# A change to a kernel

A Trainium2 kernel in raw Bass. Each change is traced through the code before it is run; then its result is given, and at the end why.

## The inputs

From the reference program:

~~~python
kernel_name = 'mk_macaron_d1_jaxref_r4_24a286'
~~~

The reference program's inputs, by name, type and shape:

~~~text
L0_attn_x: float32 [2, 2048, 256]
L0_attn_Wq: float32 [256, 256]
L0_attn_bq: float32 [256]
L0_attn_Wk: float32 [256, 256]
L0_attn_bk: float32 [256]
L0_attn_Wv: float32 [256, 256]
L0_attn_bv: float32 [256]
L0_attn_Wo: float32 [256, 256]
L0_attn_bo: float32 [256]
L0_ffn_gate_w: float32 [16, 256]
L0_ffn_Wg: float32 [16, 512, 256]
L0_ffn_Wu: float32 [16, 512, 256]
L0_ffn_Wd: float32 [16, 256, 512]
L0_ffn_Ws_g: float32 [512, 256]
L0_ffn_Ws_u: float32 [512, 256]
L0_ffn_Ws_d: float32 [256, 512]
~~~

## The kernel

This version passes the check below. Parts that the changes do not touch are left out, as marked.

~~~python
from contextlib import ExitStack
import numpy as np
B, S, D = 2, 2048, 256
N = B * S
P = 128
NT = N // P
TPB = S // P
NQ = NT // 4
E, F = 16, 512
CAP = S * 2 // E
H, HD = 16, 16
VW = HD + 1
DC = D // P
FC = F // P
ROW = D + E
WQ = 16
EPS = 1e-5
SAFE_NORMS = 14000.0
XQ_AT = 100 * 1024
EARLY = 2
# ... lines 21 to 26 stand in the diff
TURNED = 16
NBITS = 30
ROWS_RING = 4
def by_quad_of(a):
    return a.rearrange("(q t p) d -> q p t d", t=4, p=P)
def nc_at(nc):
    return nc.sbuf_base + -nc.sbuf_base % 32
class Signal:
    def __init__(self, sem, by):
        self.sem, self.by, self.base, self.total = sem, by, 0, 0
# ... lines 37 to 39 left out
    def done(self, ins):
        self.part(ins, self.by)
# ... lines 42 to 44 left out
    def at(self, n):
        return self.sem, self.base + int(n * self.by)
# ... lines 47 to 49 left out
class Steps:
    def __init__(self, sem, names):
        self.sem, self.names, self.K = sem, names, len(names)
        self.at = {n: k for k, n in enumerate(names)}
        assert len(self.at) == self.K
# ... lines 55 to 63 left out
    def done(self, ins, name):
        assert self.names[self.next] == name, (self.names[self.next], name)
        self.next = (self.next + 1) % self.K
        ins.then_inc(self.sem, 1)
    def skip(self, eng, i, names):
# ... lines 69 to 72 left out
        for n in names:
            assert self.names[self.next] == n, (self.names[self.next], n)
# ... lines 75 to 87 left out
        self.mode, self.S, self.V, self.P, self.free = None, 0, 0, 0, 0
        self.exps, self.scored, self.valued, self.masked = [], [], [], []
        self.ended, self.begin = {}, None
        self.before, self.step = None, None
# ... lines 92 to 96 left out
        o.mode, o.S, o.V, o.P, o.free = self.mode, self.S, self.V, self.P, self.free
        o.exps, o.scored, o.valued, o.masked = list(self.exps), list(self.scored), list(self.valued), list(self.masked)
        o.ended = dict(self.ended)
        o.before, o.step = self, step
        return o
class Planner:
    EXP, EXP_ENDS, SCORED, VALUED, FREED = 0.905, 1.03, 0.21, 0.1, 0.08
    DRAIN, KEYS, SCORES, ROWS, VALUES, PIECE = 0.114, 0.12, 0.213, 0.026, 0.427, 0.78
    COPY, ADD, MASK, MASK_IN, MASK_OUT = 3.0, 1.5, 0.65, 0.1, 0.8
    WAITING, LATE, WIDTH, RUN = 0.6, 2.0, 100, 3
# ... lines 107 to 109 left out
        self.NU, self.NI = len(frees), len(source)
# ... lines 111 to 124 left out
        u, at = o.S, o.pe
# ... lines 126 to 142 left out
        at = max(o.pe, o.exps[self.source[i]] + self.FREED)
# ... lines 144 to 159 left out
    def piece(self, o):
# ... lines 161 to 170 left out
        n.pe, n.mode, n.P, n.free = max(o.pe + self.DRAIN, o.bank[j % 2]) + self.PIECE, "P", k + 1, w
# ... lines 172 to 175 left out
    def plan(self):
# ... lines 177 to 180 left out
        for w in range(self.NU - self.ring):
            reached = {}
            for o in level:
                o = self.scores(o)
                for _ in range(self.RUN + 1):
                    if o is None:
                        break
                    for c in (o, self.piece(o)):
                        if c is not None:
                            late = c.act + self.EXP * (w + 4 - len(c.exps)) + self.WAITING * self.waiting(c)
# ... lines 191 to 214 left out
        while o.before is not None:
            steps.append(o.step)
# ... lines 217 to 223 left out
class Program:
# ... lines 225 to 242 left out
    def region(self, st, name, size):
        at = self.nc.sbuf_base + -self.nc.sbuf_base % 32
        st.sb(name, [P, size // 4])
        assert self.nc.sbuf_base == at + size
        return lambda n_, shape, dt, off=0: self.nc.alloc_sbuf_tensor_at(
            f"{name}_{n_}_{self.nc.next_id()}", shape, dt, offset=at + off)
    def settle(self, eng):
        eng.sem_inc(self.settled, 1)
    def scope(self):
# ... lines 252 to 254 left out
        st.sb = lambda name, shape, dt=self.f32: st.enter_context(nc.sbuf_tensor(tag + name, shape, dt))
        st.ps = lambda name, shape, dt=self.f32: st.enter_context(nc.psum_tensor(tag + name, shape, dt))
        st.sem = lambda name: st.enter_context(nc.semaphore(tag + name))
# ... lines 258 to 269 left out
    def load_constants(self, st):
        nc, ALU = self.nc, self.ALU
        self.ident = st.sb("ident", [P, P])
# ... lines 273 to 285 left out
        self.powers = st.sb("powers", [P, NBITS])
        self.gate = st.sb("gate", [P, DC, 7 * 2 * E], self.f32r)
        self.eps = st.sb("eps", [P, 1])
        self.token_of = st.sb("token_of", [P, TPB, E], self.f16)
        self.lead = st.sb("lead", [P, 2, 4])
# ... lines 291 to 296 stand in the diff
        self.lead_x = [nc.alloc_sbuf_tensor_at(f"lead_x{q}", [P, 4, D], self.f32, offset=self.stage_at + LEAD_AT + 2 * DC * 3 * D * 4 + q * 4 * D * 4)
                       for q in range(2)]
        self.qkv_raw = nc.alloc_sbuf_tensor_at("qkv_raw", [P, DC, 3 * D], self.f32, offset=QKV_AT)
        with self.scope() as t, nc.Block() as blk:
            raw, gate = t.sb("raw", [P, 2 * P]), t.sb("gate_raw", [P, DC, E])
            s_in, s_id, s_gate, s_cast = self.own.sem("in"), self.own.sem("ident_in"), self.own.sem("gate_in"), self.own.sem("cast")
            @blk.sync
            def _(sp):
# ... lines 305 to 307 left out
                sp.dma_start(self.ident[:, :], self.ins["c_ident"]).then_inc(s_id, 16)
# ... lines 309 to 316 left out
            def _(dve):
# ... lines 318 to 330 left out
                for tt in range(TPB):
                    dve.tensor_scalar(self.token_of[:, tt, :], self.place.to_broadcast([P, E]), float(tt * P), None, ALU.add)
                dve.wait_ge(s_cast, 2)
                dve.tensor_tensor(self.gate[:, :, at + E:at + 2 * E], gate[:, :, :], self.gate[:, :, at:at + E].bitcast(self.f32),
                                  ALU.subtract).then_inc(s_cast, 1)
                dve.wait_ge(s_cast, 3)
    def ffn(self, x, out, first=0, ready=0, lead=False):
        nc, ALU, ACT, AX, bass = self.nc, self.ALU, self.ACT, self.AX, self.bass
        f32, f32r, bf16 = self.f32, self.f32r, self.bf16
        J, NI, W = NQ, NQ + E, 4 * P
        KN = 6
        with self.scope() as t, nc.Block() as blk:
            KB = 1024
            region = lambda name, size: self.region(t, name, size)
            base = nc.sbuf_base + -nc.sbuf_base % 32
# ... lines 346 to 357 stand in the diff
            xq_all = hidden_at("xq", [P, J, 4, D], f32)
            gl, hf = t.sb("gl", [P, 2, W]), t.sb("hf", [P, 2, W])
            eo = t.sb("eo", [P, 2, 4, D])
            xr = t.sb("xr", [P, 2, 4, ROW])
            wt = t.sb("wt", [P, 2, 4])
# ... lines 363 to 370 left out
            pGU = t.ps("pGU", [P, 4, W])
            pD = t.ps("pD", [P, 2, 2, D])
            pX, pC = t.ps("pX", [P, W]), t.ps("pC", [P, W])
# ... lines 374 to 376 left out
            lgT = spare[:, 1, NT * E:NT * E + W]
            pL = lambda b: pD[:, b, :, :].rearrange("p r d -> p (r d)")
            by_tile = lambda b: (pX, pC)[b][:, :].rearrange("p (t h e) -> p t e h", h=2, e=E)
            pT = lambda q, c: pGU[:, 2 * (q % 2) + c, :]
# ... lines 381 to 383 left out
            ring = lambda q: (q - ready + AHEAD if ready else q) % KN
            kept = [sum(ring(q) == k for q in range(ready, J)) for k in range(KN)]
            def xq(q):
                return held(q) if ready else (self.first_x if q < first else xq_all)[:, q, :, :]
            def xn(q):
                if q < ready:
                    return self.xn_ahead[:, q, :, :] if q < AHEAD else held(q)
                return xn_all[:, ring(q), :, :]
            def row(q, j, cols):
                if q == APART and q < ready:
# ... lines 394 to 409 left out
            s_LT, s_L, s_turned, s_T, s_G, s_U, s_D, s_tot, s_rpe = (sig("pe_" + n_) for n_ in
                ("LT", "L", "rows", "T", "G", "U", "D", "tot", "route"))
            s_std, s_xn, s_xh, s_ex, s_gelu, s_hh, s_wh = (sig("act_" + n_) for n_ in
                ("std", "xn", "xh", "ex", "gelu", "hh", "wh"))
            s_st6, s_mv, s_rstd, s_shift, s_xl, s_soft, s_rowed, s_mul, s_hl, s_ev, s_wl, s_wt, s_dif, s_cnt, s_v, s_go, s_hot, s_idx = (
# ... lines 415 to 622 left out
            def _(t_):
                def turn_x(q):
                    if q >= ready:
                        t_.wait_ge(*s_xn.at(q - ready + 1))
                    elif q < AHEAD:
                        t_.wait_ge(*self.s_ahead.at(q + 1))
                    else:
                        t_.wait_ge(*self.s_norm.at(q + 1))
                    s_xh.wait(t_, 2 * (q - 1))
                    s_xl.wait(t_, 2 * (q - 1))
# ... lines 633 to 636 left out
                def logits(q):
                    t_.wait_ge(*s_xl.at(2 * (q + 1)))
                    b, r = q // 4, q % 4
                    for c in range(DC):
                        for h in range(2):
                            m = t_.matmul(pL(b), self.gate[:, c, (3 - r) * 2 * E:(3 - r) * 2 * E + P], XT[h][:, q, c, :],
                                          start=(r, c, h) == (0, 0, 0), stop=(r, c, h) == (3, DC - 1, 1))
                    s_L.done(m)
                def turn_logits(b):
                    t_.wait_ge(*s_lgT.at(b + 1))
                    for j in range(4):
                        m = t_.transpose((pX, pC)[b][:, j * P:(j + 1) * P], lgT[:, j * P:(j + 1) * P], self.ident[:, :])
# ... lines 649 to 657 left out
                def gu(s, f, hook={}):
                    i = s - 1
                    n, k, col = 4 * i + f, slot(i), column(i)
                    if f == 0:
                        s_xl.wait(t_, 2 * max(i + 1, J))
# ... lines 663 to 666 left out
                    for w, (ps, user, by) in enumerate(((pG, s_gelu, s_G), (pU, s_mul, s_U))):
                        user.wait(t_, n - 1)
                        for c in range(DC):
                            cols = slice(f * P, (f + 1) * P)
                            m = self.product3(t_, ps(f % 2), weight(k, w, 0)[:, c, cols], weight(k, w, 1)[:, c, cols],
                                              XT[0][:, col, c, :], XT[1][:, col, c, :], c == 0, c == DC - 1)
# ... lines 673 to 711 left out
                def turn(item, c):
                    if c == 0:
                        s_rows[item % 2].wait(t_, (item - J) // 2 + 1)
                    if item > J:
                        s_xl.wait(t_, 2 * (item - 1) + c + 1)
                    for q in range(4):
# ... lines 718 to 724 stand in the diff
                    if q == J - 1:
                        turn_logits(0)
                for s in range(1, J + 1):
                    gu(s, 0, {(0, 1): "a"} if s > 1 else {(0, 0): "l"})
                    gu(s, 1, {(0, 1): "b"} if s > 1 else {})
                    if s == 1:
                        t_.wait_ge(*s_soft.at(B))
                        for j in range(4):
                            m = t_.transpose(pX[:, j * P:(j + 1) * P], scores[:, j, :, :, :].rearrange("p b t e -> p (b t e)"),
                                             self.ident[:, :])
# ... lines 735 to 766 left out
            def _(a):
                def deviation(q):
                    n = q - ready
                    a.wait_ge(*s_mv.at(n + 1))
                    s_rstd.wait(a, n - 1)
                    s_std.done(a.activation(std[:, n % 2, :], mv[:, n % 2, :, 1], ACT.Sqrt, bias=self.eps[:, :]))
                def normalize(q):
                    n = q - ready
                    a.wait_ge(*s_shift.at(n + 1))
                    if ready:
                        s_LT.wait(a, ring(q) + 1 if ring(q) < AHEAD else 0)
                    elif q >= KN:
                        s_stored[q % KN].wait(a, 1)
                        s_LT.wait(a, q - KN + 1)
                    for j in range(4):
                        m = a.activation(xn(q)[:, j, :], xq(q)[:, j, :], ACT.Identity, bias=shift[:, n % 2, j:j + 1],
                                         scale=rstd[:, n % 2, j:j + 1])
                    s_xn.done(m)
                def columns(q):
                    a.wait_ge(*s_LT.at(q + 1))
                    for c in range(DC):
                        s_xh.done(a.activation(XT[0][:, q, c, :], pT(q, c), ACT.Copy))
                def gathered(item):
                    s_U.wait(a, 4 * (item - 1))
                    for c in range(DC):
                        s_T.wait(a, 2 * (item - J) + c + 1)
                        s_xh.done(a.activation(XT[0][:, column(item), c, :], turned(c), ACT.Copy))
                def logits_out(b):
                    a.wait_ge(*s_L.at((J // B) * (b + 1)))
                    s_lg.wait(a, b)
                    s_lgT.done(a.activation(lgT, pL(b), ACT.Copy))
# ... lines 798 to 801 left out
                def hidden(s, f):
# ... lines 803 to 810 left out
                    s_hh.done(a.activation(hT[0][:, i % 2, f, :], hf[:, f % 2, :], ACT.Copy))
                def split(item, w):
                    s_raw[w].wait(a, item - J + 2)
                    if item == J:
                        a.wait_ge(*s_LT.at(J))
                        for k in range(KN):
                            s_stored[k].wait(a, kept[k])
                    elif w < 2:
                        s_U.wait(a, 4 * (item - 1))
                    else:
                        s_D.wait(a, 2 * (item - 1))
                    split_hi(a, slot(item), w)
                if ready:
                    for q in range(ready, J):
# ... lines 825 to 833 stand in the diff
                else:
                    deviation(0)
                    for q in range(J + 1):
                        if q < J:
                            normalize(q)
                        if q + 1 < J:
                            deviation(q + 1)
                        if q >= 1:
                            columns(q - 1)
# ... lines 843 to 850 left out
                a.wait_ge(*s_xn.at(J - ready))
# ... lines 852 to 866 left out
                if lead:
# ... lines 868 to 870 left out
                    s_wh.done(a.activation(self.lead_w[0][:, :, :], self.qkv_raw[:, :, :], ACT.Copy))
# ... lines 872 to 874 left out
            def _(v):
                def statistics(q):
                    n = q - ready
                    if not ready:
                        v.wait_ge(*s_x[q].at(1))
                    s_mv.wait(v, n - 1)
                    for j in range(4):
                        m = v.bn_stats(st6[:, n % 2, j, :], xq(q)[:, j, :])
                    s_st6.done(m)
                    v.wait_ge(*s_st6.at(n + 1))
                    s_std.wait(v, n - 1)
                    s_shift.wait(v, n - 1)
                    self.settle(v)
                    for j in range(4):
                        m = v.bn_aggr(mv[:, n % 2, j, :], st6[:, n % 2, j, :])
                    s_mv.done(m)
                def scale(q):
                    n = q - ready
                    v.wait_ge(*s_std.at(n + 1))
                    s_xn.wait(v, n - 1)
                    s_rstd.done(v.reciprocal(rstd[:, n % 2, :], std[:, n % 2, :]))
                    v.wait_ge(*s_rstd.at(n + 1))
                    s_shift.done(v.scalar_tensor_tensor(shift[:, n % 2, :], mv[:, n % 2, :, 0], -1.0, rstd[:, n % 2, :],
                                                        ALU.mult, ALU.mult))
                def low_columns(q):
                    for c in range(DC):
                        v.wait_ge(*s_xh.at(2 * q + c + 1))
                        s_xl.done(v.tensor_tensor(XT[1][:, q, c, :], pT(q, c), XT[0][:, q, c, :].bitcast(f32), ALU.subtract))
                def softmax_in(b):
                    ts = slice(b * TPB, (b + 1) * TPB)
                    v.wait_ge(*s_lg.at(b + 1))
                    link(v, v.tensor_reduce(lg[:, ts, :], by_tile(b), AX.X, ALU.add))
                    link(v, v.tensor_reduce(mx[:, ts], lg[:, ts, :], AX.X, ALU.max))
                    s_dif.done(v.tensor_tensor(dif[:, ts, :], lg[:, ts, :], mx[:, ts].unsqueeze(2).to_broadcast([P, TPB, E]),
                                               ALU.subtract))
                def softmax_out(b):
# ... lines 911 to 913 left out
                    link(v, v.tensor_reduce(mx[:, ts], ex[:, ts, :], AX.X, ALU.add))
# ... lines 915 to 924 left out
                def side(s, h):
                    n = search.get((s, h))
                    if n is not None:
# ... lines 928 to 931 left out
                        with nc.allow_low_precision(reason="counts up to 512"):
                            s_cnt.done(v.tensor_scalar(ge[:, :], rows[:, :, :].rearrange("p j k -> p (j k)"), cand[:, :].bitcast(f32),
                                                       None, ALU.is_ge, ALU.add, accum_out=cnt[:, :]))
                        if n + 1 < NBITS:
                            link(v, v.tensor_tensor(either[:, :], cand[:, :], self.bits[:, n + 1:n + 2], ALU.bitwise_or))
                    elif hooks.index((s, h)) == NBITS if (s, h) in hooks else False:
# ... lines 938 to 947 left out
                def low(s, f):
                    i = s - 1
                    v.wait_ge(*s_hh.at(4 * i + f + 1))
                    s_hl.done(v.tensor_tensor(hT[1][:, i % 2, f, :], hf[:, f % 2, :], hT[0][:, i % 2, f, :].bitcast(f32), ALU.subtract))
                def gathered(item):
                    for c in range(DC):
                        v.wait_ge(*s_xh.at(2 * item + c + 1))
                        s_xl.done(v.tensor_tensor(XT[1][:, column(item), c, :], turned(c),
                                                  XT[0][:, column(item), c, :].bitcast(f32), ALU.subtract))
                def evacuate(s, h):
# ... lines 958 to 967 left out
                    for r in range(2):
                        q = 2 * h + r
                        if d < J:
                            m = v.scalar_tensor_tensor(eo[:, k, q, :], pD[:, h, r, :], 0.5, eo[:, k, q, :], ALU.mult, ALU.add)
# ... lines 972 to 983 left out
                    s_ev.wait(v, 2 * (item - 1))
                    col = xr[:, item % 2, :, :].rearrange("p q w -> p w q")[:, D + item - J:D + item - J + 1, :]
                    s_wt.done(v.tensor_copy(wt[:, item % 2, :].unsqueeze(1), col))
                def split(item, w):
                    s_wh.wait(v, 3 * (item - J + (0 if ready else 1)) + w + 1)
                    split_lo(v, slot(item), w, s_wl)
                if ready:
# ... lines 991 to 998 stand in the diff
                        self.s_out[k].wait(v, 2)
                    v.wait_ge(*self.s_table.at(READY + 1))
                else:
                    for q in range(J + 3):
                        if q < J:
                            statistics(q)
                        if q >= 3:
                            low_columns(q - 3)
                        if q < J:
                            scale(q)
# ... lines 1009 to 1100 left out
            def _(g):
# ... lines 1102 to 1147 left out
                for q in range(ready, J):
                    g.wait_ge(*s_xn.at(q - ready + 1))
# ... lines 1150 to 1175 left out
    def projections(self, st, x):
        nc, ALU, ACT, bass, AX = self.nc, self.ALU, self.ACT, self.bass, self.AX
        f32, f32r, bf16, sig = self.f32, self.f32r, self.bf16, self.counter
        J, W, KS = NQ, 4 * P, ROWS_RING
        with self.scope() as t, nc.Block() as blk:
# ... lines 1181 to 1211 left out
            s_std, s_xn, s_xh, s_sq, s_hi, s_ve = (sig("proj_act_" + n_) for n_ in ("std", "xn", "xh", "sq", "hi", "v"))
            s_set, s_st6, s_mv, s_rstd, s_shift, s_xl, s_turn, s_norm, s_top, s_flag = (
# ... lines 1214 to 1257 left out
            def _(t_):
                def turn(q):
                    t_.wait_ge(*s_xn.at(q + 1))
                    for c in range(DC):
                        s_xl.wait(t_, 2 * (q - 1) + c + 1)
# ... lines 1263 to 1265 left out
                def rows(n):
                    q, k = n // 4, n % 4
                    t_.wait_ge(*s_xl.at(2 * (q + 1)))
# ... lines 1269 to 1274 left out
                def first_rows():
                    cols = slice(0, P)
                    for c in range(DC):
                        t_.wait_ge(*s_xh.at(c + 1))
                        for h in range(2):
                            t_.matmul(pQ[:, 0, :], w[h][:, c, cols], xT[0][:, 0, c, :], start=(c, h) == (0, 0), stop=False)
                    for c in range(DC):
                        t_.wait_ge(*s_xl.at(c + 1))
# ... lines 1283 to 1325 left out
            def _(a):
                def deviation(q):
                    a.wait_ge(*s_mv.at(q))
                    s_rstd.wait(a, q - 2)
                    s_std.done(a.activation(std[:, q % 2, :], mv[:, q % 2, :, 1], ACT.Sqrt, bias=self.eps[:, :]))
                def normalize(q):
                    s_shift.wait(a, q)
                    s_T.wait(a, 2 * (q - 1))
                    for j in range(4):
                        m = a.activation(xn[:, q % 2, j, :], xq(q)[:, j, :], ACT.Identity, bias=shift_of(q)[:, j:j + 1],
                                         scale=rstd_of(q)[:, j:j + 1])
                        if q == 0 and j < 3:
                            s_n0.done(m)
                    s_xn.done(m)
                def columns(q):
                    s_V.wait(a, 2 * (q - 1))
                    for c in range(DC):
                        a.wait_ge(*s_T.at(2 * q + c + 1))
                        s_xh.done(a.activation(xT[0][:, q % 2, c, :], pX[:, c, :], ACT.Copy))
# ... lines 1345 to 1383 left out
            def _(v):
                def statistics(q):
                    if q == 1:
                        v.wait_ge(*s_x1.at(0))
                    else:
                        s_x[q % 3].wait(v, q // 3 + (q % 3 == 2))
                    s_mv.wait(v, q - 2)
                    for j in range(4):
                        m = v.bn_stats(st6[:, q % 2, j, :], xq(q)[:, j, :])
                    s_st6.done(m)
                    v.wait_ge(*s_st6.at(q))
                    s_std.wait(v, q - 2)
                    s_shift.wait(v, q - 2)
                    self.settle(v)
                    for j in range(4):
                        m = v.bn_aggr(mv[:, q % 2, j, :], st6[:, q % 2, j, :])
                    s_mv.done(m)
                def scale(q):
                    v.wait_ge(*s_std.at(q))
                    s_xn.wait(v, q - 1)
                    s_rstd.done(v.reciprocal(rstd[:, q % 2, :], std[:, q % 2, :]))
                    v.wait_ge(*s_rstd.at(q))
                    s_shift.done(v.scalar_tensor_tensor(shift[:, q % 2, :], mv[:, q % 2, :, 0], -1.0, rstd[:, q % 2, :],
                                                        ALU.mult, ALU.mult))
                def low_columns(q):
                    for c in range(DC):
                        v.wait_ge(*s_xh.at(2 * q + c + 1))
                        s_xl.done(v.tensor_tensor(xT[1][:, q % 2, c, :], pX[:, c, :], xT[0][:, q % 2, c, :].bitcast(f32), ALU.subtract))
                def rotate(n):
# ... lines 1413 to 1415 left out
                    if n < 4 * (S // W):
                        v.wait_ge(*(s_trig[1].at(S // W - 1) if q else s_trig[0].at(1)))
# ... lines 1418 to 1491 left out
    def exact_shift(self):
# ... lines 1493 to 1495 left out
        with self.scope() as t, nc.Block() as blk:
# ... lines 1497 to 1499 left out
            ident = t.sb("ident", [P, P], self.bf16)
            mx = t.sb("mx", [P, TPB])
            halves = t.sb("halves", [TPB, 2, P], self.f32r)
            pS = t.ps("pS", [P, S])
# ... lines 1504 to 1509 left out
            s_mask, s_ident, s_again = self.own.sem("mask"), self.own.sem("ident"), self.own.sem("again")
# ... lines 1511 to 1520 left out
            def _(sp):
                def run(sp):
                    for n in range(ROWS_RING):
                        self.s_rows[n].wait(sp, self.stored(2 * NQ, n))
# ... lines 1525 to 1548 left out
            def _(v):
                def run(v):
                    v.tensor_copy(ident[:, :], self.ident[:, :]).then_inc(s_ident, 1)
# ... lines 1552 to 1590 left out
    def load_head(self, sp, g, hh, cols, loaded):
        k, pair, base = g % 2, hh // 2, 64 * (hh % 2)
        if hh == 0:
            for n in range(ROWS_RING):
                self.s_rows[n].wait(sp, self.stored(2 * NQ // B if g < 4 else 2 * NQ, n))
# ... lines 1596 to 1603 left out
        at = 64 * (hh % 2) + 3 * HD
# ... lines 1605 to 1607 left out
    def attention(self, x, out):
        nc, ALU, ACT, bass = self.nc, self.ALU, self.ACT, self.bass
        f32, f32r, sig = self.f32, self.f32r, self.counter
# ... lines 1611 to 1615 left out
        RING = 3
        with self.scope() as t, nc.Block() as blk:
# ... lines 1618 to 1633 left out
            pS = t.ps("pS", [P, RING, 2, 512])
# ... lines 1635 to 1641 left out
            for p in range(2 * len(whole)):
                units.append(("pair", p, None))
# ... lines 1644 to 1646 left out
            NU = len(units)
# ... lines 1648 to 1654 left out
            items, known, masks = [], [], []
            for j, (g, qb) in enumerate(blocks):
# ... lines 1657 to 1659 left out
                for u, m, what, s in mine:
                    items.append((j, what, s))
                    known.append(u + 2 * m)
                    if m:
                        masks.append((u, j, what, s))
            masks.sort(key=lambda a_: (a_[0], a_[3] if a_[2] == "cut" else 0))
            mask_no = {m[1:]: n for n, m in enumerate(masks)}
            item_no = {i_: n for n, i_ in enumerate(items)}
            final = {j: max(n for n, i_ in enumerate(items) if i_[0] == j) for j in range(len(blocks))}
            first = {j: min(n for n, i_ in enumerate(items) if i_[0] == j) for j in range(len(blocks))}
# ... lines 1670 to 1673 left out
            source = [unit_of[2 * s + 1] if what == "whole" else source_of(j, s) for j, what, s in items]
            share = [1.0 if what == "whole" else (4 - s) / 4 for j, what, s in items]
            mask_of = [mask_no.get(i_) for i_ in items]
# ... lines 1677 to 1679 left out
            slot, split_at, piece_at, piece_behind = Planner(RING, source, share, mask_of, [m[0] for m in masks], frees,
                                               {n: j for j, n in first.items()}, {n: j for j, n in final.items()},
                                               pieces, [last_of(m, c) for m, c, r in pieces]).plan()
            NW = slot[-1] + 1
            late = pieces[len(piece_at):]
# ... lines 1685 to 1688 left out
            done_at = {mc[0]: w for w, mc in piece_at.items() if mc[1:] == (1, 1)}
# ... lines 1690 to 1695 left out
            heads_at = {over[g - 2] - RING: g for g in range(2, NG)}
# ... lines 1697 to 1707 left out
            table_at_of = {m: w for w, m in table_at.items()}
            bias_at = {}
            for m in range(2 * QB):
                behind = [w + 2 for w, mc in split_at.items() if mc == (m - 1, 0)]
                bias_at[quiet(max([BIASED, *behind] + ([table_at_of[m - QB] + TURNED] if m >= QB else [])), 2)] = m
            assert all(w < next(s_ for s_, mc in split_at.items() if mc == (m, 0)) for w, m in bias_at.items())
# ... lines 1714 to 1720 stand in the diff
            s_ln, self.s_norm = sig("attn_dve_ln"), sig("attn_dve_norm")
            s_ones = sig("attn_dve_ones")
            table = by_quad_of(self.table[:, 0:D])
            s_S, s_O, s_piece = (sig("attn_pe_" + n_) for n_ in ("S", "O", "piece"))
            s_exp = sig("attn_act_exp")
# ... lines 1726 to 1733 left out
            def _(sp):
# ... lines 1735 to 1748 left out
                for n in range(ROWS_RING):
                    self.s_rows[n].wait(sp, self.stored(2 * NQ, n))
                for m in range(4):
                    residual(m)
                def heads(g):
                    sp.wait_ge(*s_S.at(over[g - 2] + 1))
# ... lines 1755 to 1767 left out
                for w in range(NW):
# ... lines 1769 to 1774 left out
                    if w == ahead_at:
                        sp.wait_ge(*s_S.at(over[NG - 2] + 1))
                        for q in range(AHEAD):
                            self.s_ahead.done(sp.dma_start(self.xn_ahead[:, q, :, :], table[q]))
# ... lines 1779 to 1781 left out
            def _(t_):
# ... lines 1783 to 1787 left out
                def here(j, h):
                    g = blocks[j][0]
                    if (g, h) not in arrived:
                        arrived.add((g, h))
                        self.s_ld[g % 2][h].wait(t_, g // 2 + 1)
                    if (g, blocks[j][1]) == (0, QB // 2) and "rest" not in arrived:
                        arrived.add("rest")
                        t_.wait_ge(*self.s_rest.at(1))
                def scores(u):
                    kind, a_, b_ = units[u]
                    s_exp.wait(t_, u - RING + 1)
                    to = pS[:, u % RING, :, :]
# ... lines 1800 to 1813 left out
                    s_S.done(m)
                def values(n):
                    j, what, s = items[n]
                    g, qb = blocks[j]
                    if what == "whole":
                        kt, off, wd = whole[s][1], 0, 512
                        t_.wait_ge(*s_exp.at(unit_of[2 * s + 1] + 1))
                        from_ = lambda e: pr[:, (4 * s + e) % (4 * NR), :]
                    else:
                        kt, off, wd = 4 * qb + s, P * s, 512 - P * s
                        s_exp.wait(t_, source_of(j, s) + 1)
                        from_ = lambda e: (prs[:, j % 2, e, 0:384], prs[:, j % 2, 4 + e % 2, 256 * (e // 2):256 * (e // 2) + 256],
                                           prs[:, j % 2, e, 384:512])[s - 1]
                    if items[n] in mask_no:
                        t_.wait_ge(*s_mask.at(mask_no[items[n]] + 1))
                    if n == first[j]:
                        assert off == 0
                        s_copy.wait(t_, j - 1)
                        s_free.wait(t_, max([place[p] + 1 for p, i in piece_behind.items() if i % 2 == j % 2 and i < j], default=0))
# ... lines 1833 to 1836 left out
                    s_O.done(m)
                def project(m_, c, r):
# ... lines 1839 to 1841 left out
                    if (m_, c, r) in late:
                        t_.wait_ge(*s_exp.at(NU))
                        to = at_end(m_, c, r)
# ... lines 1845 to 1853 left out
                for u in range(RING):
                    scores(u)
                n = 0
                for w in range(NW):
                    if w + RING < NU:
                        scores(w + RING)
                    while n < len(items) and slot[n] == w:
                        values(n)
                        n += 1
# ... lines 1863 to 1868 stand in the diff
            def _(a):
                for u, (kind, a_, b_) in enumerate(units):
                    a.wait_ge(*s_S.at(u + 1))
                    if kind == "pair":
                        s = a_ // 2
                        if s >= NR:
                            s_O.wait(a, item_no[whole[s - NR][0], "whole", s - NR] + 1)
                        at = 2 * (a_ % (2 * NR))
                        to = pr[:, at:at + 2, :]
                    else:
                        if a_ >= 2:
# ... lines 1880 to 1885 stand in the diff
                    g.wait_ge(*s_exp.at(u + 1))
                    self.settle(g)
                    if what == "whole":
                        blk_ = pr[:, (4 * s) % (4 * NR):(4 * s) % (4 * NR) + 4, 0:P]
                    elif s == 2:
# ... lines 1891 to 1893 left out
                    s_mask.done(g.affine_select(out=blk_, in_=blk_, compare_op=ALU.is_ge, fill=0.0, base=0,
                                                pattern=[[0, GH], [1, P]], channel_multiplier=-1))
            @blk.vector
            def _(v):
                blocks_of = lambda a_: a_.rearrange("p (k d) -> p k d", d=2 * HD)
                flat = lambda a_: a_.rearrange("p k d -> p (k d)")
                def turn(j, part=slice(0, 512)):
                    v.wait_ge(*s_O.at(final[j] + 1))
                    s_y.wait(v, j)
                    s_copy.done(v.transpose(tO[:, part], pO[:, j % 2, part]))
                def heads_of(j, part=slice(0, 16), again=0):
                    g, qb = blocks[j]
                    c = (g % GB) // 2
                    if j == 0:
                        for k in range(ROWS_RING):
                            self.s_rows[k].wait(v, self.stored(2 * NQ, k))
# ... lines 1910 to 1917 left out
                def split(m, c, part=slice(0, 512), again=0):
# ... lines 1919 to 1926 left out
                    s_yT.done(v.tensor_scalar(yT[0][:, part], yq[:, part], bias_v[:, c:c + 1], None, ALU.add))
                    v.wait_ge(*s_yT.at(2 * k + 1 + 2 * again))
                    s_yT.done(v.scalar_tensor_tensor(yT[1][:, part], yq[:, part], bias_v[:, c:c + 1], yT[0][:, part].bitcast(f32),
                                                     ALU.add, ALU.subtract))
                def with_bias(m):
                    s_xin[m % 4].wait(v, m // 4 + 1)
                    v.wait_ge(*s_b.at(2))
                    s_xb.done(v.tensor_tensor(mine_of(m), mine_of(m), bias[:, :].unsqueeze(1).to_broadcast([P, 4, D]), ALU.add))
                def add(m, c, r):
                    v.wait_ge(*s_xb.at(m + 1))
                    if c == 1:
                        v.wait_ge(*s_free.at(place[m, 0, 1] + 1))
                    v.wait_ge(*s_piece.at(place[m, c, r] + 1))
                    two = acc[:, 4 * (m % QB) + 2 * r:4 * (m % QB) + 2 * r + 2, :]
                    from_ = at_end(m, c, r) if (m, c, r) in late else pO[:, piece_behind[m, c, r] % 2, :]
                    s_free.done(v.tensor_tensor(two, from_.rearrange("p (t d) -> p t d", d=D), two, ALU.add))
# ... lines 1943 to 1947 left out
                def statistics(m):
                    v.wait_ge(*s_free.at(place[m, 1, 1] + 1))
                    for j in range(4):
                        i = v.bn_stats(st6[:, j, :], mine_of(m)[:, j, :])
                    link(i)
                    self.settle(v)
                    for j in range(4):
                        i = v.bn_aggr(mv[:, j, :], st6[:, j, :])
                    link(i)
                def inverse_root():
                    link(v.tensor_scalar(var[:, :], mv[:, :, 1], EPS, None, ALU.add))
                    link(v.tensor_scalar(half_var[:, :], var[:, :], -0.5, None, ALU.mult))
                    link(v.tensor_scalar(seed[:, :], var[:, :].bitcast(self.i32), 1, None, ALU.logical_shift_right))
                    link(v.tensor_scalar(root[:, :].bitcast(self.i32), seed[:, :], -1.0, float(0x5f3759df), ALU.mult, ALU.add))
                    for _ in range(4):
                        link(v.tensor_tensor(square[:, :], root[:, :], root[:, :], ALU.mult))
                        link(v.tensor_tensor(square[:, :], square[:, :], half_var[:, :], ALU.mult))
                        link(v.scalar_tensor_tensor(root[:, :], square[:, :], 1.5, root[:, :], ALU.add, ALU.mult))
                    link(v.scalar_tensor_tensor(shift[:, :], mv[:, :, 0], -1.0, root[:, :], ALU.mult, ALU.mult))
                def normalize(m):
                    if m != APART:
                        s_out[m % 4].wait(v, m // 4 + 1)
                    for j in range(4):
                        i = v.tensor_scalar(rows_of(m, j), mine_of(m)[:, j, :], root[:, j:j + 1], shift[:, j:j + 1], ALU.mult, ALU.add)
                    self.s_norm.done(i)
                s_ones.done(v.memset(sk[:, 1, :, :].bitcast(f32), 1.0))
                for n in range(NW):
                    if n in stats_at:
                        statistics(stats_at[n])
                    if n in root_at:
                        inverse_root()
                    if n in norm_at:
                        normalize(norm_at[n])
                    if n == 60:
# ... lines 1982 to 1984 left out
                        s_wh.done(v.tensor_tensor(wo[1][:, :, :], raw[:, :, :], wo[0][:, :, :].bitcast(f32), ALU.subtract))
# ... lines 1986 to 1988 left out
                    if n in piece_at:
                        add(*piece_at[n])
# ... lines 1991 to 1994 left out
                for m, c in quads:
                    if (m, c, 0) in late and (m, c) != quads[-1]:
                        split(m, c)
                j = len(blocks) - 1
                for again in range(2):
                    turn(j, slice(256 * again, 256 * again + 256))
# ... lines 2001 to 2008 stand in the diff
            assert nc_at(self.nc) == self.stage_at
            self.sq_at, self.sk_at = (self.region(st, n_, 32 * 1024) for n_ in ("sq", "sk"))
            self.sq = self.sq_at("rows", [P, 2, 2, S], self.f32r)
            self.sk = self.sk_at("rows", [P, 2, 2, S], self.f32r)
            self.s_clear = sig("pool_clear")
            self.vres = st.sb("vres", [P, NT, H * VW + 16])
            self.rows_at = self.region(st, "rows", 32 * 1024)
            assert nc_at(self.nc) == self.stage_at + XQ_AT + 32 * 1024
# ... lines 2017 to 2023 left out
def build(nc, ins, out):
    prog = Program(nc, ins, out)
    with prog.scope() as st:
# ... lines 2027 to 2030 left out
        prog.ffn(prog.x2, out, ready=READY)
def layout(inputs):
    a = {k: np.asarray(v) for k, v in inputs.items()}
# ... lines 2034 to 2063 left out
def kernel(**inputs):
# ... lines 2065 to 2069 left out
    ins = {n: nc.dram_tensor(n, a.shape, mybir.dt.from_np(a.dtype), kind="ExternalInput").ap()
           for n, a in arrays.items()}
# ... lines 2072 to 2075 left out
~~~

## The check

Each version is built for the chip and then run in the instruction-level simulator with its race detector on. The run must end, and the outputs must be finite and agree with the reference within bounds. A version can fail by a data race, a semaphore race, a deadlock, NaN or inf, wrong values, a read of memory that it has not written, or a refusal by the build. The simulator fills memory that was never written with NaN and refuses most reads of bytes that still belong to an earlier tile.

## Change 1, to the kernel above

~~~diff
--- before.py
+++ after.py
@@ -21,6 +21,8 @@
 WARM = 128
 LEAD_AT = 16 * 1024
 QKV_AT = 216 * 1024
+COLUMNS_AT = (32 * 1024, 64 * 1024)
+TURNED_EARLY = 2
 AHEAD, READY, APART = 4, 7, 6
 LOADS = 30
 BIASED = 62
@@ -291,6 +293,8 @@
         self.settled = st.sem("settled")
         self.stage_at = nc.sbuf_base + -nc.sbuf_base % 32
         self.first_x = nc.alloc_sbuf_tensor_at("first_x", [P, EARLY, 4, D], self.f32, offset=self.stage_at + XQ_AT)
+        self.columns = [nc.alloc_sbuf_tensor_at(f"columns_ahead{h}", [P, NQ, DC, 4 * P], self.f32r, offset=self.stage_at + COLUMNS_AT[h])
+                        for h in range(2)]
         self.xn_ahead = nc.alloc_sbuf_tensor_at("xn_ahead", [P, AHEAD, 4, D], self.f32, offset=self.stage_at)
         self.lead_w = [nc.alloc_sbuf_tensor_at(f"lead_w{h}", [P, DC, 3 * D], self.f32r, offset=self.stage_at + LEAD_AT + h * DC * 3 * D * 4)
                        for h in range(2)]
@@ -346,12 +350,16 @@
             assert base == self.stage_at
             weights_at = [region("weights0", 24 * KB)]
             raw = [t.sb("raw_g", [P, DC, F]), t.sb("raw_u", [P, DC, F])]
-            columns_at = [region(f"columns{h}", 32 * KB) for h in range(2)]
+            columns_start, columns_at = [], []
+            for h in range(2):
+                columns_start.append(nc.sbuf_base + -nc.sbuf_base % 32)
+                columns_at.append(region(f"columns{h}", 32 * KB))
             raw.append(t.sb("raw_d", [P, FC, D]))
             assert nc.sbuf_base == base + XQ_AT
             hidden_at = region("hidden", 32 * KB)
             weights_at.append(region("weights1", 24 * KB))
             XT = [columns_at[h]("XT", [P, J, DC, W], f32r) for h in range(2)]
+            assert [base + COLUMNS_AT[h] for h in range(2)] == [columns_start[h] for h in range(2)]
             wts = [weights_at[k]("wts", [P, 6, DC * F], f32r) for k in range(2)]
             xn_all = weights_at[0]("xn", [P, KN, 4, D], f32)
             hT = [hidden_at(f"hT{h}", [P, 2, FC, W], f32r, 16 * KB * h) for h in range(2)]
@@ -718,7 +726,7 @@
                         m = t_.transpose(turned(c)[:, q * P:(q + 1) * P], xr[:, item % 2, q, c * P:(c + 1) * P], self.ident[:, :])
                     s_T.done(m)
                 for q in range(J + 2):
-                    if q < J:
+                    if (TURNED_EARLY if ready else 0) <= q < J:
                         turn_x(q)
                     if q >= 2:
                         logits(q - 2)
@@ -825,9 +833,8 @@
                         deviation(q)
                         if q > ready:
                             normalize(q - 1)
-                        columns(q - ready)
                     normalize(J - 1)
-                    for q in range(J - ready, J):
+                    for q in range(TURNED_EARLY, J):
                         columns(q)
                         if q == J - 2:
                             logits_out(0)
@@ -991,8 +998,7 @@
                     for q in range(ready, J):
                         statistics(q)
                         scale(q)
-                        low_columns(q - ready)
-                    for q in range(J - ready, J):
+                    for q in range(1, J):
                         low_columns(q)
                     softmax_in(0)
                     for k in range(4):
@@ -1714,7 +1720,10 @@
             ahead_at = over[NG - 2] - 1
             assert max(table_at) < NW and len(heads_at) == NG - 2
             s_w, s_b = sig("attn_w", 16), sig("attn_bias", 16)
-            at_end = lambda m, c, r: pS[:, late.index((m, c, r)) % RING, late.index((m, c, r)) // RING, :]
+            assert len(late) <= 2
+            at_end = lambda m, c, r: pS[:, RING - 1, late.index((m, c, r)), :]
+            s_LT, s_xh, s_xl = sig("pe_LT"), sig("act_xh"), sig("dve_xl")
+            pT = lambda q, c: pS[:, q, c, :]
             s_xin = [sig(f"attn_x{k}", 16) for k in range(4)]
             self.s_out = s_out = [sig(f"attn_out{k}", 16) for k in range(4)]
             self.s_table, self.s_ahead = sig("attn_table", 16), sig("attn_ahead", 16)
@@ -1863,6 +1872,13 @@
                     if w in piece_at:
                         project(*piece_at[w])
                 assert n == len(items)
+                t_.wait_ge(*s_exp.at(NU))
+                for q in range(TURNED_EARLY):
+                    t_.wait_ge(*self.s_ahead.at(q + 1))
+                    for j in range(4):
+                        for c in range(DC):
+                            m = t_.transpose(pT(q, c)[:, j * P:(j + 1) * P], self.xn_ahead[:, q, j, c * P:(c + 1) * P], self.ident[:, :])
+                    s_LT.done(m)
                 for piece in late:
                     project(*piece)
             @blk.scalar
@@ -1880,6 +1896,11 @@
                             s_O.wait(a, max(item_no[a_ - 2, "cut", c] for c in ((1, 3), (1, 3), (2,))[b_]) + 1)
                         to = prs[:, a_ % 2, 2 * b_:2 * b_ + 2, :]
                     s_exp.done(a.activation(to, pS[:, u % RING, :, :], ACT.Exp, scale=HD ** -0.5))
+                a.wait_ge(*s_S.at(NU))
+                for q in range(TURNED_EARLY):
+                    a.wait_ge(*s_LT.at(q + 1))
+                    for c in range(DC):
+                        s_xh.done(a.activation(self.columns[0][:, q, c, :], pT(q, c), ACT.Copy))
             @blk.gpsimd
             def _(g):
                 for u, j, what, s in masks:
@@ -2001,8 +2022,13 @@
                 for again in range(2):
                     heads_of(j, slice(8 * again, 8 * again + 8), again)
                     split(*quads[-1], slice(256 * again, 256 * again + 256), again)
-                for piece in late:
+                for piece in late[:-1]:
                     add(*piece)
+                v.wait_ge(*s_O.at(len(items)))
+                for c in range(DC):
+                    v.wait_ge(*s_xh.at(c + 1))
+                    s_xl.done(v.tensor_tensor(self.columns[1][:, 0, c, :], pT(0, c), self.columns[0][:, 0, c, :].bitcast(f32), ALU.subtract))
+                add(*late[-1])
     def attn(self, x, out):
         sig = self.counter
         with self.scope() as st:
~~~

### Trace

1. Hunks in order.
- Constants: `COLUMNS_AT = (32K, 64K)` and `TURNED_EARLY = 2`.
- Constants scope: `columns_ahead0/1`, each [128, 8, 2, 512] f32r, aliased at `stage_at` + 32K and + 64K.
- `ffn` layout: records `columns_start` and asserts that it equals those offsets.
- `ffn` PE: `turn_x` starts at q=2 when `ready`.
- `ffn` ACT: `columns(q)` runs for 2..7 only.
- `ffn` DVE: `low_columns(q)` runs for 1..7 only.
- `attention` setup: `at_end` moves to `pS[:, 2, 0..1]`; new signals `pe_LT`, `act_xh`, `dve_xl`; new view `pT`.
- `attention` PE: 16 transposes of `xn_ahead` for q=0,1 before the late pieces.
- `attention` ACT: four copies into `columns[0]`.
- `attention` DVE: two subtracts into `columns[1]` q=0, placed before the last `add`.

2. Space and offsets in `ffn`. `NQ` = 32/4 = 8, so one columns tensor takes 8·2·512·4 = 32 KB per partition. `weights0` is 0–24K, the two raw tensors are 4 KB each (24–32K), columns0 is 32–64K, columns1 is 64–96K and `raw_d` is 96–100K. That agrees with the existing `assert nc.sbuf_base == base + XQ_AT`. The new assert holds, and `XT[h]` names the bytes of `columns_ahead{h}`. No new region is reserved.

3. Which attention bytes do the new writes cover? `sq` is 0–32K, `sk` 32–64K, `vres` 32·288·4 = 36 KB at 64–100K. ACT writes `columns[0]` q=0,1, bytes 32–40K, which is the first 8 KB of `sk[:, 0]`. Its readers are the score matmuls. `a.wait_ge(*s_S.at(NU))` comes first and covers every unit, and a unit's scores cannot finish before their loads have arrived. Closed by that wait.

4. DVE writes `columns[1]` q=0, bytes 64–68K, the head of `vres`. Its readers are the value matmuls, and `v.wait_ge(*s_O.at(len(items)))` counts all of them. `lead_x` ends at 16+12+8 = 36K, but belongs to the lead of the projections, before attention. Closed.

5. PSUM. `pS` has 3·2 banks of 2 KB. `pT(0)` takes its banks 0,1, `pT(1)` takes 2,3, and the late pieces take 4,5. PE waits `s_exp.at(NU)` before the first transpose, so every Exp read of `pS` has ended. For q=0, ACT copies c=0 and signals; DVE reads bank 0 while ACT reads bank 1. For c=1, DVE waits xh 2, so ACT is by then in bank 2 or 3. The two late pieces have separate banks and `assert len(late) <= 2` guards them. Each `add` waits on `s_piece`. No bank collision appears.

6. Are the new instructions legal? The transposes take fp32 `xn_ahead` and fp32 `ident`, with an fp32 output in PSUM, 128 columns each. The DVE subtract takes one tensor from PSUM and one from SBUF, which keeps within the one PSUM input that the Trainium skill's PSUM page allows. The ACT write goes to SBUF. Closed.

7. Can the new waits form a cycle inside attention? PE needs `s_exp.at(NU)` and `s_ahead`. SP issues the `xn_ahead` loads after `s_S.at(over[NG - 2] + 1)`, long before the end. ACT needs `s_LT` 1 and 2 from PE, with nothing from the late pieces. DVE finishes `split(*quads[-1], ...)` before its new waits, so the late projections still receive `yT`. `add(*late[:-1])` waits on a PE piece that follows the transposes, and these need nothing of DVE. `late[-1]` is still added last, so the `s_free` order is the same. No cycle.

8. Handover to `ffn`. ACT waits LT 3 for q=2, DVE waits xh 3 and 4 for q=1, and PE's `turn_x(2)` waits xh 2 and xl 2. These numbers include attention's 2 LT, 4 xh and 2 xl increments. They are consistent only if the second lookup of `pe_LT`, `act_xh` and `dve_xl` does not restart `base`. If it restarts, `turn_x(2)` waits for 2 xh that ACT gives only after LT 3, which is a hang. The body of `counter` and the lines that set `base` are left out, so this stays a possible fault. The exact reuse of the `ffn` names and the exact counts point towards carrying over.

9. `low_columns(1)` in `ffn` reads `pGU` banks 2,3 for data that attention left in `pS[:, 1]`. The two coincide if both are the first PSUM tensor of their scope; each is the first one printed. `turn_x(2)` goes to `pGU` 0,1, whose data DVE consumed in attention. `turn_x(3)` writes 2,3 and waits xl 4, which follows `low_columns(1)`. Under carried counts this closes.

10. Who writes `xn_ahead` before PE reads it, and does the wait prove it? SP runs `for q in range(AHEAD): self.s_ahead.done(sp.dma_start(self.xn_ahead[:, q, :, :], table[q]))`. These are four DMAs on one semaphore, 16 each, with no wait between them. The new PE code waits `self.s_ahead.at(q + 1)`, that is base+16 for q=0 and base+32 for q=1, out of a total of base+64.

11. Can other increments meet base+16? The Trainium skill's DMA page states that each participating engine posts its own +1 when its data lands, that completion is not FIFO per issuing queue, and that two DMAs in flight on one semaphore can satisfy an intermediate wait before the earlier one has landed. Ten increments of DMA 0 plus six of DMA 1 make 16 while part of `xn_ahead[:, 0]` is stale. Unless something else orders the loads before PE's wait, the wait is ambiguous in the sense of a semaphore race.

12. Does anything else on PE order the loads first? `t_.wait_ge(*s_exp.at(NU))` follows Exp and scores, which do not read `xn_ahead`; SP's loads are after a score wait, not before one. No printed engine waits `s_ahead.at(AHEAD)` on a path to this PE instruction. Much time passes, but time is not an order. The older waits of the same form are in `ffn`, in a later block, where an unprinted end-of-block wait may have completed the count. The moved read is inside the block that issues the loads. The per-slot semaphores elsewhere (`s_x[q]`, `s_xin[m % 4]`, `self.s_rows[n]`) avoid exactly this shape. The suspicion stands.

13. Weighing. SBUF aliasing, PSUM banks and operand rules close. Two possible faults remain: the intermediate waits on `s_ahead`, in printed lines and met first, inside attention; and the counter base at the `ffn` entry, which depends on left-out lines. A pass would need something else that orders the loads before this wait, plus carried counts. The forecast is a semaphore race at the new `s_ahead.at(q + 1)` wait.

Verdict before the run: it fails with a semaphore race (chance of passing: 42 in 100).

### Result

The version read memory that it had not written, or went out of bounds.

~~~text
RuntimeError: Attempt to read data for sbuf tensor columns0_XT_15677_15678 (id: 146) accessed memory that's potentially conflicting with
  - columns_ahead0_51 (line 296, 
~~~

## Trying a fix

The message, cut after "(line 296, ", refuses a read through `columns0_XT`, the handle of `ffn`, because its bytes belong to `columns_ahead0`. Attention's ACT writes q=0,1 through `self.columns[0]`; the ready `ffn` no longer rewrites them, yet `logits(0)` reads them through a freshly allocated `XT`. Equal offsets, proved by the new assert, do not make one owner. `XT` must be `self.columns` in the ready call, as `xn_ahead` already keeps one handle. That covers every reader. The same slip stands in PSUM: `low_columns(1)` reads through `pGU` what PE wrote through `pS`. Its scope has ended, so those two subtracts belong in attention, beside q=0. Taken by themselves, the intermediate `s_ahead` waits of steps 10 to 12 also prove no landed load; a wait for all `AHEAD` loads does.

~~~diff
--- before.py
+++ after.py
@@ -359,5 +359,5 @@
             hidden_at = region("hidden", 32 * KB)
             weights_at.append(region("weights1", 24 * KB))
-            XT = [columns_at[h]("XT", [P, J, DC, W], f32r) for h in range(2)]
+            XT = self.columns if ready else [columns_at[h]("XT", [P, J, DC, W], f32r) for h in range(2)]
             assert [base + COLUMNS_AT[h] for h in range(2)] == [columns_start[h] for h in range(2)]
             wts = [weights_at[k]("wts", [P, 6, DC * F], f32r) for k in range(2)]
@@ -999,5 +999,5 @@
                         statistics(q)
                         scale(q)
-                    for q in range(1, J):
+                    for q in range(TURNED_EARLY, J):
                         low_columns(q)
                     softmax_in(0)
@@ -1874,6 +1874,6 @@
                 assert n == len(items)
                 t_.wait_ge(*s_exp.at(NU))
+                t_.wait_ge(*self.s_ahead.at(AHEAD))
                 for q in range(TURNED_EARLY):
-                    t_.wait_ge(*self.s_ahead.at(q + 1))
                     for j in range(4):
                         for c in range(DC):
@@ -2026,7 +2026,8 @@
                     add(*piece)
                 v.wait_ge(*s_O.at(len(items)))
-                for c in range(DC):
-                    v.wait_ge(*s_xh.at(c + 1))
-                    s_xl.done(v.tensor_tensor(self.columns[1][:, 0, c, :], pT(0, c), self.columns[0][:, 0, c, :].bitcast(f32), ALU.subtract))
+                for q in range(TURNED_EARLY):
+                    for c in range(DC):
+                        v.wait_ge(*s_xh.at(2 * q + c + 1))
+                        s_xl.done(v.tensor_tensor(self.columns[1][:, q, c, :], pT(q, c), self.columns[0][:, q, c, :].bitcast(f32), ALU.subtract))
                 add(*late[-1])
     def attn(self, x, out):
~~~

Writer and reader now share one handle in SBUF, and no PSUM value crosses the scope. Attention gives 4 xh and 4 xl; `turn_x(3)` needs exactly 4 of each, and `low_columns(2)` starts at xh 5. The added writes cover 68 to 72 KB of `vres`, behind the wait for all value matmuls. Banks 2 and 3 are read behind ACT. Left-out counter code, or an unprinted reader of the old tensors, could still hide a second fault. Chance of passing: 75 in 100.

The patched version passed the check.

The run confirms the patch as a whole; no hunk was tested alone, and it was not run on a chip. The shared handle cures the ownership fault. The PSUM crossing was never reported, so moving quad 1's subtracts is unproven as a need; it puts them ahead of the last `add` and out of `ffn`. The wait at `AHEAD` orders more than the message asked: quad 0's transposes now wait for all four loads.

## Why change 1 failed

The stated check decides the case: most reads are refused while their bytes still belong to another tensor, and this one was. Before the change this `ffn` wrote every quad through `XT` before reading it, so the old owner never mattered.

The failing version's assert already proved equal offsets, and dtype and shape match, so the SBUF edit only satisfies the ownership check. For this fault a chip would read the intended bytes. The PSUM crossing would also need equal banks, and those allocations are partly left out.

The trace in hindsight. Step 2 stopped short at "`XT[h]` names the bytes of `columns_ahead{h}`". That is true of the addresses, but the trace then treated the two as one tensor. Asking who writes quads 0 and 1 under `XT` would have shown the failure.

Step 9 settled `pS` data read through `pGU` by position alone. No run reported that crossing, and the patched version no longer has it.

Step 13's "SBUF aliasing, PSUM banks and operand rules close" is false for SBUF aliasing, where the reported fault lies.

Steps 10 to 13 ranked the intermediate `s_ahead` waits first. The reported failure is a different one, and the failing run reached `ffn` with those waits in place. The DMA page's warning about in-flight DMAs sharing a semaphore still stands for a chip (not run). The patched version waits for all `AHEAD` loads there, so its pass does not show whether the checker would accept the intermediate waits.

Step 8's doubt about the counter base concerns names and counts that the patched version also relies on; its pass makes a restarted base unlikely.

To carry over. When a change moves a tensor's first write into an earlier phase through a fixed-address alias, check that every later read of the data so written uses the tensor object that wrote it, in SBUF and in PSUM; another tensor on those bytes may be read once it has written them itself. An assert on equal offsets proves the address but not ownership in the checker.
